# A change to a kernel

A Trainium2 kernel in Tile for eight cores. Each change is traced through the code before it is run; then its result is given, and at the end why.

## The inputs

From the reference program:

~~~python
kernel_name = 'mk_xattn_seq_d2_seqx_r4_a4f9e6'
~~~

The reference program's inputs, by name, type and shape, before any split over the cores:

~~~text
x: bfloat16 [2, 1024, 256]
ctx_1024: bfloat16 [2, 77, 256]
L0_xattn_Wq: bfloat16 [256, 256]
L0_xattn_bq: bfloat16 [256]
L0_xattn_Wk: bfloat16 [256, 256]
L0_xattn_bk: bfloat16 [256]
L0_xattn_Wv: bfloat16 [256, 256]
L0_xattn_bv: bfloat16 [256]
L1_xattn_sa_in_w: bfloat16 [768, 256]
L1_xattn_sa_in_b: bfloat16 [768]
L1_xattn_sa_out_w: bfloat16 [256, 256]
L1_xattn_sa_out_b: bfloat16 [256]
L1_xattn_ln1_g: bfloat16 [256]
L1_xattn_ln1_b: bfloat16 [256]
L1_xattn_cq_w: bfloat16 [256, 256]
L1_xattn_cq_b: bfloat16 [256]
L1_xattn_ck_w: bfloat16 [256, 256]
L1_xattn_ck_b: bfloat16 [256]
L1_xattn_cv_w: bfloat16 [256, 256]
L1_xattn_cv_b: bfloat16 [256]
L1_xattn_co_w: bfloat16 [256, 256]
L1_xattn_co_b: bfloat16 [256]
L1_xattn_ln2_g: bfloat16 [256]
L1_xattn_ln2_b: bfloat16 [256]
L1_xattn_w1: bfloat16 [1024, 256]
L1_xattn_b1: bfloat16 [1024]
L1_xattn_w2: bfloat16 [256, 1024]
L1_xattn_b2: bfloat16 [256]
L1_xattn_ln3_g: bfloat16 [256]
L1_xattn_ln3_b: bfloat16 [256]
~~~

## The kernel

This version passes the check below. Parts that the changes do not touch are left out, as marked.

~~~python
import functools
from concourse import mybir, bass
from concourse.masks import make_identity
from concourse.libnrt import (
    TRN2_NUM_CORES_PER_NODE,
    PhysicalAddress,
    get_dma_mask_from_physical,
    logical_to_physical_core_id,
)
from concourse.kernels.custom_comms.operand import DstId, remote_transfer
F32 = mybir.dt.float32
BF = mybir.dt.bfloat16
# ... lines 13 to 15 left out
AX = mybir.AxisListType
EN = mybir.EngineType
NODE = TRN2_NUM_CORES_PER_NODE
KC = 77
# ... lines 20 to 27 left out
def exchange_plan(node_id_4):
    phys_of = [logical_to_physical_core_id(lg, node_id_4, trn_type="TRN2") for lg in range(NODE)]
    progs = {}
    for lg, ps in enumerate(phys_of):
# ... lines 32 to 34 left out
        for x in (1, 2, 3):
# ... lines 36 to 41 left out
            writes.append((x - 1, pd, engines))
        progs[ps] = writes
    return progs
def kernel(tc, ins, outs):
    nc = tc.nc
    with (
        tc.sbuf_pool(name="cst", bufs=1) as cst,
        tc.sbuf_pool(name="pp", bufs=3) as pp,
        tc.sbuf_pool(name="sm", bufs=2) as sm,
# ... lines 51 to 53 left out
    ):
        xr = cst.tile([128, 2, 3, 528], BF, name="xr")
        every = cst.tile([128, 2, 8, 256], BF, name="every")
        with tc.collective(replica_groups=[list(range(8))], shared_outs=[xr[:], every[:]], sems=4) as cc:
            body(tc, nc, ins, outs, cst, pp, sm, psS, psO, psM, xr, every, cc)
def body(tc, nc, ins, outs, cst, pp, sm, psS, psO, psM, xr, every, cc):
    L0 = lambda n: ins["L0_xattn_" + n]
    L1 = lambda n: ins["L1_xattn_" + n]
    mtile = lambda shape, dt, nm: psM.tile(shape, dt, name=nm, tag="M")
    s2tile = lambda shape, dt, nm: psS.tile(shape, dt, name=nm, tag="S")
    otile = lambda: psO.tile([128, 16, 17], F32, name="O", tag="O")
# ... lines 65 to 68 left out
    x_sb = cst.tile([128, 2, 256], BF, name="x_sb")
    wq_n = cst.tile([128, 2, 256], BF, name="wq_n")
    ctx_sb = cst.tile([KC, 256], BF, name="ctx_sb")
# ... lines 72 to 78 left out
    nc.sync.dma_start(out=x_sb[:], in_=ins["x"][0].rearrange("(t p) d -> p t d", p=128))
# ... lines 80 to 97 left out
    b1r = cst.tile([4, 2, 128], BF, name="b1r")
    for i, ap in enumerate((L1("cq_b"), L1("ck_b"), sab[512:768], L1("ln2_g"), L1("ln2_b"), L1("ln3_g"), L1("ln3_b"))):
        nc.sync.dma_start(out=vB_[2 * i:2 * i + 2, :], in_=two(ap))
    for r, n in ((RSO, "sa_out_b"), (RCV, "cv_b"), (RCO, "co_b"), (RB2, "b2")):
        nc.sync.dma_start(out=rows[:, r, 0:256], in_=row1(L1(n)))
    nc.sync.dma_start(out=b1r[:], in_=L1("b1").rearrange("(f k m) -> k f m", f=2, k=4))
    sel4 = cst.tile([4, 4, 128], BF, name="sel4")
    dum = cst.tile([1, 1], F32, name="dum")
# ... lines 106 to 111 stand in the diff
    nc.vector.memset(wqM[:].bitcast(U32), 0)
    nc.vector.memset(rows[:, RZ, :], 0.0)
    nc.vector.memset(rows[:, RONE, :], 1.0)
    ones_c = cst.tile([128, 1], BF, name="ones_c")
    nc.vector.memset(ones_c[:], 1.0)
    vA0 = cst.tile([KC, 16, 17], BF, name="vA0")
    nc.vector.memset(vA0[:, :, 16:17], 1.0)
    kv = [cst.tile([128, 528], BF, name=f"kv{t}") for t in range(2)]
    kT_v = lambda ap: ap[:, 0:256].rearrange("p (h n) -> p h n", h=2)
    vA_v = lambda ap: ap[:, 256:528].rearrange("p (h e) -> p h e", e=17)
    for t in range(2):
        nc.vector.memset(vA_v(kv[t][:])[:, :, 16:17], 1.0)
    vA1 = cst.tile([KC, 16, 17], BF, name="vA1")
    nc.vector.memset(vA1[:, :, 16:17], 1.0)
    neghalf = cst.tile([128, 1], F32, name="neghalf")
    ebase = cst.tile([128, 1], F32, name="ebase")
    nc.vector.memset(neghalf[:], -0.5)
    nc.vector.memset(ebase[:], 1.2840254166877414)
    nc.gpsimd.dma_start(out=rows[:, RBV, 0:256], in_=row1(L0("bv")))
    nc.gpsimd.dma_start(out=vL_[4:6, :], in_=two(L1("ln1_g")))
    nc.gpsimd.dma_start(out=vL_[6:8, :], in_=two(L1("ln1_b")))
    nc.gpsimd.dma_start(out=vL_[0:4, :], in_=two(sab[0:512]))
    unpad = lambda ap: ap.rearrange("p (h e) -> p h e", e=16)
    par = lambda ap, e: ap.rearrange("p a (j e d) -> p a j e d", e=2, d=16)[:, :, :, e, :]
# ... lines 136 to 141 stand in the diff
        nc.vector.reduce_sum(mE[:], ident[:].rearrange("p (j e d) -> p e j d", e=2, d=16), axis=AX.XY)
        nc.vector.reduce_sum(m8[:], ident[:].rearrange("p (j d) -> p j d", j=8), axis=AX.X)
        nc.vector.reduce_sum(m32[:], ident[:].rearrange("p (j d) -> p j d", j=4), axis=AX.X)
        xT = cst.tile([128, 2, 2, 128], BF, name="xT")
        px = mtile([128, 2, 2, 128], BF, "px")
        for t in range(2):
            for c in range(2):
                nc.tensor.transpose(px[:, t, c, :], x_sb[:, t, c * 128:(c + 1) * 128], ident[:])
# ... lines 150 to 154 left out
        pvec = mtile([128, 4], BF, "pvec")
        nc.tensor.transpose(pvec[:], vA_[:], ident[0:4, 0:4])
        pc = mtile([128, 2, 128], BF, "pc")
        for c in range(2):
            nc.tensor.transpose(pc[:, c, 0:KC], ctx_sb[:, c * 128:(c + 1) * 128], ident[0:KC, 0:KC])
# ... lines 160 to 162 left out
        nc.vector.tensor_tensor(out=colQ[:], in0=colA[:, 0].unsqueeze(2).to_broadcast([128, 2, 2]),
                                in1=mE[:].unsqueeze(1).to_broadcast([128, 2, 2]), op=ALU.mult)
        ctxT = cst.tile([128, 2, KC], BF, name="ctxT")
        nc.scalar.copy(ctxT[:], pc[:, :, 0:KC])
# ... lines 167 to 171 left out
        def addcol(out, ps, cols, act):
            n = out.shape[1]
            if act:
                for g in range(n):
                    nc.scalar.activation(out[:, g, :], ps[:, g, :], AF.Identity, bias=cols[:, g:g + 1])
            else:
                nc.vector.tensor_tensor(out=out, in0=ps, in1=cols.unsqueeze(2).to_broadcast([128, n, out.shape[2]]), op=ALU.add)
# ... lines 179 to 181 left out
        kT0 = cst.tile([128, 2, KC], BF, name="kT0")
        pqs = [s2tile([128, 4, 128], F32, "pq") for t in range(2)]
        qproj(pqs[0], wqM, lambda c: xT[:, 0, c, :])
        addcol(q4(qT0[0]), pqs[0][:], flat(colQ[:]), False)
        pk = mtile([128, 2, KC], F32, "pk")
        for hf in range(2):
# ... lines 188 to 192 left out
        def scores(S, np_, kT, q, jp):
            for hf in range(2):
                for b in range(2):
                    c0 = b * 512 + hf * 256
                    r = slice(64 * jp + 32 * b, 64 * jp + 32 * b + 32)
                    nc.tensor.matmul(S[0:np_, c0:c0 + 256], lhsT=kT[r, hf, :],
                                     rhs=q[r, hf, :, :].rearrange("p e n -> p (e n)"),
                                     start=True, stop=True, tile_position=(64 * jp + 32 * b, 0))
        def pvmm(O, Pm, np_, vA, jp, start, last):
            for hf in range(2):
                for b in range(2):
                    for e in range(2):
                        h = 8 * hf + 4 * jp + 2 * b + e
                        c0 = b * 512 + hf * 256 + e * 128
                        nc.tensor.matmul(O[:, h, :], lhsT=Pm[0:np_, c0:c0 + 128], rhs=vA[:, h, :],
                                         start=start, stop=start or (last and hf + b + e == 3))
        def expu(S, np_):
            Pm = pp.tile([128, 1024], BF, name="Pm")
            nc.scalar.activation(Pm[0:np_, :], S[0:np_, :], AF.Exp, scale=0.25)
            return Pm
        def step(gen, n=1):
            for _ in range(n):
                if next(gen, "end") == "end":
                    return False
            return True
        ckT = cst.tile([128, 2, 256], BF, name="ckT")
        cvT = cst.tile([128, 2, 256], BF, name="cvT")
        soT = cst.tile([128, 2, 256], BF, name="soT")
        coT = cst.tile([128, 2, 256], BF, name="coT")
        w1T = cst.tile([128, 2, 1024], BF, name="w1T")
# ... lines 223 to 229 stand in the diff
        cbB = cst.tile([128, 2, 256], F32, name="cbB")
        x1 = cst.tile([128, 2, 256], F32, name="x1")
        def evac(out, in_, act):
            (nc.scalar.copy if act else nc.vector.tensor_copy)(out, in_)
        def fill(mk, n, w=512):
            f = mk([128, 512], F32, "fill")
            for _ in range(n):
                nc.tensor.matmul(f[:, 0:w], lhsT=ident[:], rhs=sa_n[:, 0:2, :].rearrange("p a n -> p (a n)")[:, 0:w], start=True, stop=True)
        def prep_sa():
            for c in range(2):
                pt = mtile([128, 6, 128], BF, "pt")
                for o in range(6):
                    nc.tensor.transpose(pt[:, o, :], sa_n[:, o, c * 128:(c + 1) * 128], ident[:])
                evac(saT[:, c, :], pt[:].rearrange("p a n -> p (a n)"), True)
                yield
            pvl = s2tile([128, 8], BF, "pvl")
            nc.tensor.transpose(pvl[:], vL_[:], ident[0:8, 0:8])
            nc.vector.tensor_copy(colL[:], pvl[:])
            yield
        def wT(nat, na, nd, out, act):
            k = max(1, 4 // na)
            for c0 in range(0, nd, k):
                kk = min(k, nd - c0)
                pt = mtile([128, kk, na, 128], BF, "pt")
                for c in range(kk):
                    for o in range(na):
                        nc.tensor.transpose(pt[:, c, o, :], nat[:, o, (c0 + c) * 128:(c0 + c + 1) * 128], ident[:])
                evac(out[:, c0:c0 + kk, :], pt[:].rearrange("p c a n -> p c (a n)"), act)
                yield
        def prep_a(act):
            yield from wT(cq_n, 2, 2, cqT, act)
            pvb = mtile([128, 14], BF, "pvecB")
# ... lines 262 to 268 stand in the diff
            for hf in range(2):
                for c in range(2):
                    nc.tensor.matmul(pk1[:, hf, :], lhsT=ckT[:, c, hf * 128:(hf + 1) * 128], rhs=ctxT[:, c, :], start=(c == 0), stop=(c == 1))
            nc.vector.tensor_tensor(out=kT1[:], in0=pk1[:], in1=colB[:, 2:4].unsqueeze(2).to_broadcast([128, 2, KC]), op=ALU.add)
            for hf in range(2):
                nc.gpsimd.tensor_tensor(out=bd[:, hf], in0=kT1[:, hf, :].unsqueeze(1).to_broadcast([128, 8, KC]),
                                        in1=m8[:].unsqueeze(2).to_broadcast([128, 8, KC]), op=ALU.mult)
            yield
            yield from wT(so_n, 2, 2, soT, act)
            pb = mtile([128, 256], F32, "prso")
            for c in range(2):
                nc.tensor.matmul(pb[:], lhsT=colBb[:, 4 + c:5 + c].to_broadcast([128, 128]), rhs=soT[:, c, :], start=(c == 0), stop=False)
            nc.tensor.matmul(pb[:], lhsT=rows[:, RONE, 0:128], rhs=rows[:, RSO, 0:256], start=False, stop=True)
            rsoB = cst.tile([128, 256], F32, name="rsoB")
            nc.vector.tensor_copy(rsoB[:], pb[:])
            yield
            pb = mtile([128, 2, 256], F32, "pbb")
            nc.tensor.matmul(pb[:, 0], lhsT=rows[:, RONE, 0:128], rhs=rows[:, RCO, 0:256], start=True, stop=True)
            nc.tensor.matmul(pb[:, 1], lhsT=rows[:, RONE, 0:128], rhs=rows[:, RB2, 0:256], start=True, stop=True)
            nc.vector.tensor_copy(cbB[:], pb[:])
            for t in range(2):
                nc.gpsimd.tensor_tensor(out=x1[:, t, :], in0=x1[:, t, :], in1=rsoB[:], op=ALU.add)
            yield
        def prep_b(act):
            yield from wT(cv_n, 2, 2, cvT, act)
            pv1 = mtile([KC, 256], F32, "pv1")
            for c in range(2):
                nc.tensor.matmul(pv1[:], lhsT=ctxT[:, c, :], rhs=cvT[:, c, :], start=(c == 0), stop=False)
            nc.tensor.matmul(pv1[:], lhsT=rows[:, RONE, 0:KC], rhs=rows[:, RCV, 0:256], start=False, stop=True)
            evac(vA1[:, :, 0:16], unpad(pv1[:]), act)
            yield
            yield from wT(co_n, 2, 2, coT, act)
        def prep_w():
            for c in range(2):
                for o0 in range(0, 8, 4):
                    pt = mtile([128, 4, 128], BF, "pt")
                    for o in range(4):
                        nc.tensor.transpose(pt[:, o, :], w1_n[:, o0 + o, c * 128:(c + 1) * 128], ident[:])
                    nc.vector.tensor_copy(w1T[:, c, o0 * 128:(o0 + 4) * 128], pt[:].rearrange("p a n -> p (a n)"))
                    yield
            yield from wT(w2_n, 2, 8, w2T, False)
        def prep_all():
            yield from prep_a(True)
            yield from prep_b(False)
            yield from prep_w()
        prep = prep_all()
# ... lines 315 to 318 left out
        def l0_S(i):
            t, jp = LU[i]
            Ss[i] = s2tile([128, 1024], F32, "S")
            scores(Ss[i], KC, kT0, qT0[t], jp)
        def l0_PV(i):
            t, jp = LU[i]
            pvmm(O0[t], Ps[i], KC, vA0, jp, True, False)
        l0_S(0)
        l0_S(1)
        Ps[0] = expu(Ss[0], KC)
        Ps[1] = expu(Ss[1], KC)
        pv = mtile([KC, 256], F32, "pv")
        nc.tensor.matmul(pv[:], lhsT=rows[:, RONE, 0:KC], rhs=rows[:, RBV, 0:256], start=True, stop=False)
        for c in range(2):
            nc.tensor.matmul(pv[:], lhsT=ctxT[:, c, :], rhs=wv[:, c, :], start=False, stop=(c == 1))
        nc.vector.tensor_copy(vA0[:, :, 0:16], unpad(pv[:]))
        l0_S(2)
        Ps[2] = expu(Ss[2], KC)
        l0_PV(0)
        l0_S(3)
        Ps[3] = expu(Ss[3], KC)
# ... lines 340 to 344 left out
        def recip(O, out):
            nc.vector.reciprocal(out, O[:, :, 16])
        def normalize(O, rc, out_ap):
            nc.vector.tensor_tensor(out=out_ap, in0=O[:, :, 0:16],
                                    in1=rc.unsqueeze(2).to_broadcast([128, 16, 16]), op=ALU.mult)
        def flag_a(sums):
            mx = sm.tile([128, 1], F32, name="mx")
            nc.vector.tensor_reduce(mx[:], sums, axis=AX.X, op=ALU.max)
            ind = sm.tile([128, 1], BF, name="ind")
            nc.vector.tensor_scalar(ind[:], mx[:], BIG, None, op0=ALU.is_gt)
            return ind
        def flag_b(ind, nm):
            pf = mtile([1, 1], F32, "pf")
            nc.tensor.matmul(pf[:], lhsT=ind[:], rhs=ones_c[:], start=True, stop=True)
            fl = cst.tile([1, 1], I32, name="fl_" + nm)
            nc.vector.tensor_copy(fl[:], pf[:])
            return fl
        def flag(sums, nm):
            return flag_b(flag_a(sums), nm)
        def load_flag(fl):
            return nc.values_load(fl[:], engines=[EN.PE, EN.DVE, EN.Pool, EN.SP, EN.Activation])
        def slow_attention(qsel, kTl, vAl, att):
            nk = len(kTl)
            kk = kTl[0].shape[2]
            halves = [range(k0, min(k0 + 4, nk)) for k0 in range(0, nk, 4)]
            for hf in range(2):
                with tc.For_i(0, 4, 1) as j:
                    for e in range(2):
                        qs = sm.tile([128, 128], BF, name="sl_q")
                        qsel(qs, hf, j, e)
                        Sl = []
                        m = sm.tile([128, 2], F32, name="sl_m")
                        for i, ks in enumerate(halves):
                            S = mtile([128, len(ks), kk], F32, "Sslow")
                            Sl.append(S)
                            for k in ks:
                                nc.tensor.matmul(S[:, k - ks[0], :], lhsT=qs[:], rhs=kTl[k][:, hf, :], start=True, stop=True)
                            nc.vector.tensor_reduce(m[:, i:i + 1], S[:], axis=AX.XY, op=ALU.max)
                        if len(halves) == 2:
                            nc.vector.tensor_tensor(out=m[:, 0:1], in0=m[:, 0:1], in1=m[:, 1:2], op=ALU.max)
                        d = sm.tile([128, nk, kk], F32, name="sl_d", tag="sl_d")
                        for i, ks in enumerate(halves):
                            nc.vector.tensor_scalar(d[:, ks[0]:ks[-1] + 1], Sl[i][:], m[:, 0:1], None, op0=ALU.subtract)
                        df = d[:].rearrange("p a b -> p (a b)")
                        Pq = sm.tile([128, nk, kk], BF, name="sl_p", tag="sl_p")
                        nc.gpsimd.tensor_tensor(out=Pq[:].rearrange("p a b -> p (a b)"), in0=ebase[:].to_broadcast([128, nk * kk]), in1=df, op=ALU.pow)
                        pt = mtile([128, nk, 128], BF, "sl_t")
                        for k in range(nk):
                            nc.tensor.transpose(pt[0:kk, k, :], Pq[:, k, :], ident[:])
                        PT = sm.tile([128, nk, 128], BF, name="sl_pt", tag="sl_pt")
                        nc.vector.tensor_copy(PT[0:kk], pt[0:kk])
                        po = mtile([128, 17], F32, "sl_o")
                        for k in range(nk):
                            nc.tensor.matmul(po[:], lhsT=PT[0:kk, k, :],
                                             rhs=vAl[k].rearrange("p (f a) d -> p f a d", f=8)[:, bass.ds(4 * hf + j, 1), e, :].rearrange("p f d -> p (f d)"),
                                             start=(k == 0), stop=(k == nk - 1))
                        rc = sm.tile([128, 1], F32, name="sl_rc")
                        nc.vector.reciprocal(rc[:], po[:, 16:17])
                        nc.vector.tensor_scalar(
                            att[:].rearrange("p (f a) d -> p f a d", f=8)[:, bass.ds(4 * hf + j, 1), e, :].rearrange("p f d -> p (f d)"),
                            po[:, 0:16], rc[:], None, op0=ALU.mult)
        def ln_bn(xin):
            st = sm.tile([128, 6], F32, name="st")
            nc.vector.bn_stats(st[:], xin)
            return st
        def ln_stats(xin):
            return ln_fin(ln_bn(xin))
        def ln_fin(st):
            ag = sm.tile([128, 2], F32, name="ag")
            nc.vector.bn_aggr(ag[:], st[:])
            rs = sm.tile([128, 1], F32, name="rs")
            ve = sm.tile([128, 1], F32, name="ve")
            nc.vector.tensor_scalar(ve[:], ag[:, 1:2], EPS, None, op0=ALU.add)
            nc.gpsimd.tensor_tensor(out=rs[:], in0=ve[:], in1=neghalf[:], op=ALU.pow)
            return ag, rs
        def ln_apply(xin, ag, rs):
            xh = sm.tile([128, 256], BF, name="xh")
            nc.vector.tensor_scalar(xh[:], xin, ag[:, 0:1], rs[:], op0=ALU.subtract, op1=ALU.mult)
            return xh
        def ln_transpose(mk, xh, gcol, bcol, outT, act_half):
            pts = [mk([128, 128], BF, "ptl") for c in range(2)] if act_half else [mk([128, 2, 128], BF, "ptl")]
            for c in range(2):
                nc.tensor.transpose(pts[c][:] if act_half else pts[0][:, c, :], xh[:, c * 128:(c + 1) * 128], ident[:])
            for c in range(2):
                src = pts[c][:] if act_half else pts[0][:, c, :]
                if c == 1 and act_half:
                    nc.scalar.activation(outT[:, c, :], src, AF.Identity, bias=bcol[:, c:c + 1], scale=gcol[:, c:c + 1])
                else:
                    nc.vector.tensor_scalar(outT[:, c, :], src, gcol[:, c:c + 1], bcol[:, c:c + 1], op0=ALU.mult, op1=ALU.add)
# ... lines 434 to 436 left out
        def l0_x1(t, att):
            nc.vector.tensor_tensor(out=x1[:, t, :], in0=att[:].rearrange("p h d -> p (h d)"), in1=x_sb[:, t, :], op=ALU.add)
            return ln_stats(x1[:, t, :])
        rcs = [cst.tile([128, 2, 16], F32, name=f"rcs0_{t}") for t in range(2)]
        atts = [cst.tile([128, 16, 16], F32, name=f"att0_{t}") for t in range(2)]
        fl = [None, None]
        lns = [None, None]
        def l0_norm(t):
            recip(O0[t], rcs[t][:, 0])
            normalize(O0[t], rcs[t][:, 0], atts[t][:])
        def l0_flag(t):
            nc.vector.tensor_copy(rcs[t][:, 1], O0[t][:, :, 16])
            return flag_a(rcs[t][:].rearrange("p a h -> p (a h)"))
        def l0_lt(t, xh, mk):
            for c in range(2):
                pt = mk([128, 128], BF, "ptl")
                nc.tensor.transpose(pt[:], xh[:, c * 128:(c + 1) * 128], ident[:])
                if c == 1 and t == 0:
                    nc.scalar.activation(xn1[t][:, c, :], pt[:], AF.Identity, bias=colL[:, 6 + c:7 + c], scale=colL[:, 4 + c:5 + c])
                else:
                    nc.vector.tensor_scalar(xn1[t][:, c, :], pt[:], colL[:, 4 + c:5 + c], colL[:, 6 + c:7 + c], op0=ALU.mult, op1=ALU.add)
        def l0_if(t):
            rv = load_flag(fl[t])
            with tc.If(rv > 0):
                att2 = sm.tile([128, 16, 16], F32, name="att2")
                slow_attention(lambda qs, hf, j, e: nc.vector.tensor_scalar(qs[:], q4(qT0[t])[:, 2 * hf + e, :], m32[:, bass.ds(j, 1)], None, op0=ALU.mult),
                               [kT0[:]], [vA0[:]], att2)
                ag, rs = l0_x1(t, att2)
                ln_transpose(mtile, ln_apply(x1[:, t, :], ag, rs), colL[:, 4:6], colL[:, 6:8], xn1[t], False)
        l0_norm(0)
        lns[0] = l0_x1(0, atts[0])
        l0_PV(3)
        step(psa)
        ind0 = l0_flag(0)
        step(prep, 2)
        xh0 = ln_apply(x1[:, 0, :], *lns[0])
        fl[0] = flag_b(ind0, "l0_0")
# ... lines 474 to 481 stand in the diff
                for slot, pd, eng in exchange_plan(arm.node_id_4 & 1)[arm.pa.phys]:
                    pa = PhysicalAddress.from_phys(pd)
                    trs.append(remote_transfer(
                        dst_ids=[DstId(rid=pa.rid, pnc=pa.pnc)], dma_engine_mask=eng, remote_sem=cc.sems[t].sem,
                        src=kv[t][:], dst=xr[:, t, slot, :]))
                cc.remote_dma_fused(trs)
            cc.wait_inc(cc.sems[t], 15, acquire=[xr[:, t]])
        class QKV:
            def __init__(self, t):
                self.t = t
                self.src = lambda c: xn1[t][:, c, :]
            def k(self):
                self.psk = mtile([128, 2, 128], F32, "pk")
                for hf in range(2):
                    for c in range(2):
                        nc.tensor.matmul(self.psk[:, hf, :], lhsT=saT[:, c, 256 + hf * 128:256 + (hf + 1) * 128], rhs=self.src(c), start=(c == 0), stop=(c == 1))
# ... lines 498 to 504 stand in the diff
                addcol(qb[t][:], psq[:], colL[:, 0:2], False)
            def qx(self, hf, nv):
                t = self.t
                for i in range(8):
                    if i < nv:
                        nc.vector.tensor_scalar(qM[t][:, hf, i, :], qb[t][:, hf, :], m8[:, i:i + 1], None, op0=ALU.mult)
                    else:
                        nc.scalar.mul(qM[t][:, hf, i, :], qb[t][:, hf, :], m8[:, i:i + 1])
            def v(self):
# ... lines 514 to 536 stand in the diff
        x3 = cst.tile([128, 2, 256], F32, name="x3")
        x2b = cst.tile([128, 2, 256], F32, name="x2b")
        x3b = cst.tile([128, 2, 256], F32, name="x3b")
        xn2 = [cst.tile([128, 2, 128], BF, name=f"xn2_{t}") for t in range(2)]
        q2 = [cst.tile([128, 2, 128], BF, name=f"q2_{t}") for t in range(2)]
        xn3 = [cst.tile([128, 2, 128], BF, name=f"xn3_{t}") for t in range(2)]
        yo = [cst.tile([128, 256], BF, name=f"yo_{t}") for t in range(2)]
        def outproj(mk, att, wTt, xin, xout, nf=0):
            af = att[:].rearrange("p h d -> p (h d)")
            pt = mk([128, 2, 128], BF, "pto")
            for c in range(2):
                nc.tensor.transpose(pt[:, c, :], af[:, c * 128:(c + 1) * 128], ident[:])
            aT = sm.tile([128, 2, 128], BF, name="aT")
            nc.vector.tensor_copy(aT[:], pt[:])
            yield
            py = mk([128, 256], F32, "py")
# ... lines 553 to 718 stand in the diff
            for f in range(8):
                nc.tensor.matmul(py[:], lhsT=hT[t][:, f, :], rhs=w2T[:, f, :], start=(f == 0), stop=(f == 7))
        def ffn3c(t, py):
            nc.vector.tensor_tensor(out=yo[t][:], in0=py[:], in1=x3b[:, t, :], op=ALU.add)
            cc.remote_dma_broadcast_einops(every[:, t], yo[t][:], remote_sem=cc.sems[2 + t], repeat="R p f -> S p R f")
            cc.wait_inc(cc.sems[2 + t], 16, acquire=[every[:, t]])
            of = outs[0].rearrange("b s d -> (b s) d").rearrange("(r t p) d -> p t r d", t=2, p=128)
            nc.sync.dma_start(out=of[:, t], in_=every[:, t])
        U = [(t, k, hf) for t in range(2) for k in (0, 2, 3, 4, 1, 5, 6, 7) for hf in range(2)]
        def S_of(i):
            t, k, hf = U[i]
            S = s2tile([128, 1024], F32, "S")
            for b in range(2):
                nc.tensor.matmul(S[:, 512 * b:512 * b + 512], lhsT=kTs[k][:, hf, :],
                                 rhs=qM[t][:, hf, 4 * b:4 * b + 4, :].rearrange("p i n -> p (i n)"), start=True, stop=True)
            return S
        S = {0: S_of(0)}
        P = {}
        posts = []
        def do_pv(i):
            t, k, hf = U[i]
            Pm = P.pop(i)
            for a in range(8):
                h = 8 * hf + a
# ... lines 743 to 761 stand in the diff
                zero_O(1)
# ... lines 763 to 797 stand in the diff
~~~

## The check

Each version is built for the chip and then run in the instruction-level simulator with its race detector on. The run must end, and the outputs must be finite and agree with the reference within bounds. A version can fail by a data race, a semaphore race, a deadlock, NaN or inf, wrong values, a read of memory that it has not written, or a refusal by the build. The simulator fills memory that was never written with NaN and refuses most reads of bytes that still belong to an earlier tile. Tile gives a tile its slot at its first write; tiles of one tag take their slots in the order in which the code first writes them, while other ready work may be reordered; a deadlock over slots is found when the kernel is built.

## Change 1, to the kernel above

~~~diff
--- before.py
+++ after.py
@@ -106,6 +106,7 @@
     nc.vector.memset(dum[:], 0.0)
     ident = cst.tile([128, 128], BF, name="ident")
     make_identity(nc, ident[:])
+    nident = cst.tile([128, 128], BF, name="nident")
     wqM = cst.tile([128, 2, 2, 2, 128], BF, name="wqM")
     saT = cst.tile([128, 2, 768], BF, name="saT")
     cqT = cst.tile([128, 2, 256], BF, name="cqT")
@@ -136,6 +137,7 @@
     with tc.manual_schedule(engines={EN.PE, EN.Activation, EN.DVE}):
         nc.scalar.activation(dum[:], dum[:], AF.Exp)
         nc.vector.tensor_copy(sel4[:], ident[0:4, 0:4].unsqueeze(2).to_broadcast([4, 4, 128]))
+        nc.vector.tensor_scalar(nident[:], ident[:], -1.0, None, op0=ALU.mult)
         mE = cst.tile([128, 2], F32, name="mE")
         m32 = cst.tile([128, 4], F32, name="m32")
         m8 = cst.tile([128, 8], F32, name="m8")
@@ -223,7 +225,6 @@
         w2T = cst.tile([128, 8, 256], BF, name="w2T")
         colL = cst.tile([128, 8], F32, name="colL")
         bd = cst.tile([128, 2, 8, KC], BF, name="bd")
-        colC = cst.tile([128, 2], F32, name="colC")
         colB = cst.tile([128, 14], F32, name="colB")
         colBb = cst.tile([128, 14], BF, name="colBb")
         kT1 = cst.tile([128, 2, KC], BF, name="kT1")
@@ -262,7 +263,6 @@
             nc.tensor.transpose(pvb[:], vB_[:], ident[0:14, 0:14])
             nc.vector.tensor_copy(colB[:], pvb[:])
             nc.vector.tensor_copy(colBb[:], pvb[:])
-            nc.vector.tensor_scalar(colC[:], colB[:, 0:2], -0.25, None, op0=ALU.mult)
             yield
             yield from wT(ck_n, 2, 2, ckT, act)
             pk1 = mtile([128, 2, KC], F32, "pk1")
@@ -474,8 +474,8 @@
         recip(O0[1], rcs[1][:, 0])
         l0_lt(0, xh0, s2tile)
         normalize(O0[1], rcs[1][:, 0], atts[1][:])
+        nc.vector.tensor_tensor(out=x1[:, 1, :], in0=atts[1][:].rearrange("p h d -> p (h d)"), in1=x_sb[:, 1, :], op=ALU.add)
         l0_if(0)
-        nc.vector.tensor_tensor(out=x1[:, 1, :], in0=atts[1][:].rearrange("p h d -> p (h d)"), in1=x_sb[:, 1, :], op=ALU.add)
         def send(t):
             for arm in tc.SwitchCoreId([EN.Pool], n=NODE if same else 4 * NODE):
                 trs = []
@@ -498,7 +498,7 @@
                 addcol(kT_v(kv[self.t][:]), self.psk[:], colL[:, 2:4], self.t == 0)
             def q(self):
                 t = self.t
-                psq = mtile([128, 2, 128], F32, "pq")
+                psq = (mtile if t else s2tile)([128, 2, 128], F32, "pq")
                 for hf in range(2):
                     for c in range(2):
                         nc.tensor.matmul(psq[:, hf, :], lhsT=saT[:, c, hf * 128:(hf + 1) * 128], rhs=self.src(c), start=(c == 0), stop=(c == 1))
@@ -514,23 +514,18 @@
                 psv = mtile([128, 256], F32, "pv")
                 for c in range(2):
                     nc.tensor.matmul(psv[:], lhsT=self.src(c), rhs=saT[:, c, 512:768], start=(c == 0), stop=(c == 1))
-                evac(vA_v(kv[self.t][:])[:, :, 0:16], unpad(psv[:]), self.t == 0)
+                evac(vA_v(kv[self.t][:])[:, :, 0:16], unpad(psv[:]), False)
                 send(self.t)
         O1 = [None, None]
         def zero_O(t):
             O1[t] = otile()
             nc.tensor.matmul(O1[t][:].rearrange("p h d -> p (h d)"), lhsT=rows[:, RZ, 0:128], rhs=rows[:, RZ, :], start=True, stop=False)
         p0 = QKV(0)
+        p0.k()
+        p0.v()
         p0.q()
-        p0.k()
         p0.qx(0, 6)
-        p0.v()
-        p0.qx(1, 6)
-        step(prep)
-        st1 = ln_bn(x1[:, 1, :])
-        lns[1] = ln_fin(st1)
-        ind1 = l0_flag(1)
-        zero_O(0)
+        lns[1] = ln_fin(ln_bn(x1[:, 1, :]))
         kTs = [kT_v(kv[t][:]) for t in range(2)] + [kT_v(xr[:, t, s, :]) for t in range(2) for s in range(3)]
         vAs = [vA_v(kv[t][:]) for t in range(2)] + [vA_v(xr[:, t, s, :]) for t in range(2) for s in range(3)]
         x2 = cst.tile([128, 2, 256], F32, name="x2")
@@ -553,166 +548,136 @@
             for c in range(2):
                 nc.tensor.matmul(py[:], lhsT=aT[:, c, :], rhs=wTt[:, c, :], start=(c == 0), stop=(c == 1))
             nc.vector.tensor_tensor(out=xout, in0=py[:], in1=xin, op=ALU.add)
-        def sa_tail(mk, t, sums, att, hold):
-            yield from outproj(mk, att, soT, x1[:, t, :], x2[:, t, :])
-            ag, rs = ln_stats(x2[:, t, :])
-            nc.gpsimd.tensor_tensor(out=x2b[:, t, :], in0=x2[:, t, :], in1=cbB[:, 0], op=ALU.add)
+        def tail(mk, t, att, wTt, xin, xout, xoutb, bias, lc, outT, sums, hold, spl=True):
+            split = t == 1 and spl
+            yield from outproj(mk, att, wTt, xin, xout)
+            ag, rs = ln_stats(xout)
+            nc.gpsimd.tensor_tensor(out=xoutb, in0=xout, in1=bias, op=ALU.add)
             if sums is not None:
                 ind = flag_a(sums)
             yield
             if sums is not None:
-                hold.append(flag_b(ind, f"sa_{t}"))
-            xh = ln_apply(x2[:, t, :], ag, rs)
-            yield
-            ln_transpose(mk, xh, colB[:, 6:8], colB[:, 8:10], xn2[t], t == 1 and sums is not None)
-            yield
+                hold.append(flag_b(ind, f"tail_{lc}_{t}"))
+            xh = ln_apply(xout, ag, rs)
+            yield
+            ln_transpose(mk, xh, colB[:, lc:lc + 2], colB[:, lc + 2:lc + 4], outT, split)
+            yield
+        def sa_tail(mk, t, att, sums, hold, split=True):
+            yield from tail(mk, t, att, soT, x1[:, t, :], x2[:, t, :], x2b[:, t, :], cbB[:, 0], 6, xn2[t], sums, hold, split)
+        def ca_tail(mk, t, att, sums, hold):
+            yield from tail(mk, t, att, coT, x2b[:, t, :], x3[:, t, :], x3b[:, t, :], cbB[:, 1], 10, xn3[t], sums, hold)
+        def attend(O):
+            sums = sm.tile([128, 2, 16], F32, name="sums")
+            recip(O, sums[:, 0])
+            att = sm.tile([128, 16, 16], BF, name="attb")
+            normalize(O, sums[:, 0], att[:])
+            return att, sums
         def post(t):
-            mk = mtile if t == 0 else s2tile
-            sums = sm.tile([128, 2, 16], F32, name="sums")
-            recip(O1[t], sums[:, 0])
-            att = sm.tile([128, 16, 16], BF, name="attb")
-            normalize(O1[t], sums[:, 0], att[:])
+            mk = mtile
+            att, sums = attend(O1[t])
             nc.vector.tensor_copy(sums[:, 1], O1[t][:, :, 16])
+            sums = sums[:].rearrange("p a h -> p (a h)")
             yield
             hold = []
-            yield from sa_tail(mk, t, sums[:].rearrange("p a h -> p (a h)"), att, hold)
+            yield from sa_tail(mk, t, att, sums, hold)
             rv = load_flag(hold[0])
             with tc.If(rv > 0):
                 att2 = sm.tile([128, 16, 16], BF, name="att2b", tag="attb")
                 slow_attention(lambda qs, hf, j, e: nc.vector.tensor_copy(qs[:], qM[t][:, hf].rearrange("p (j e) n -> p j e n", e=2)[:, bass.ds(j, 1), e, :].rearrange("p j n -> p (j n)")),
                                kTs, vAs, att2)
-                for _ in sa_tail(mtile, t, None, att2, None):
+                for _ in sa_tail(mtile, t, att2, None, None, False):
                     pass
-            P2 = sm.tile([128, 4, 4 * KC], BF, name="P2")
+            pss = [mk([128, 128], F32, "pq2") for _ in range(2)]
+            for hf in range(2):
+                for c in range(2):
+                    nc.tensor.matmul(pss[hf][:], lhsT=cqT[:, c, hf * 128:(hf + 1) * 128], rhs=xn2[t][:, c, :], start=(c == 0), stop=(c == 1))
+            for hf in range(2):
+                if t and hf:
+                    nc.scalar.activation(q2[t][:, hf, :], pss[hf][:], AF.Identity, bias=colB[:, hf:hf + 1])
+                else:
+                    nc.vector.tensor_scalar(q2[t][:, hf, :], pss[hf][:], colB[:, hf:hf + 1], None, op0=ALU.add)
+            yield
             O2 = otile()
-            def q2proj():
-                pss = [mk([128, 128], F32, "pq2") for _ in range(2)] if t else [mk([128, 2, 128], F32, "pq2")]
-                for hf in range(2):
-                    for c in range(2):
-                        nc.tensor.matmul(pss[hf][:] if t else pss[0][:, hf, :], lhsT=cqT[:, c, hf * 128:(hf + 1) * 128], rhs=xn2[t][:, c, :], start=(c == 0), stop=(c == 1))
-                for hf in range(2):
-                    src = pss[hf][:] if t else pss[0][:, hf, :]
-                    if t and hf:
-                        nc.scalar.activation(q2[t][:, hf, :], src, AF.Identity, bias=colC[:, hf:hf + 1], scale=-0.25)
-                    else:
-                        nc.vector.tensor_scalar(q2[t][:, hf, :], src, colB[:, hf:hf + 1], -0.25, op0=ALU.add, op1=ALU.mult)
-            def scm(S, q):
-                nc.tensor.matmul(S[:] if t == 0 else S, lhsT=q2[t][:, q // 2, :],
+            S2, T2, P2, m2 = {}, {}, {}, {}
+            def sc(q):
+                if t == 0:
+                    S2[q] = mk([128, 4 * KC], F32, "S2")[:]
+                elif q % 2 == 0:
+                    pair = s2tile([128, 2, 512], F32, "S2")
+                    S2[q], S2[q + 1] = pair[:, 0, 0:4 * KC], pair[:, 1, 0:4 * KC]
+                nc.tensor.matmul(S2[q], lhsT=q2[t][:, q // 2, :],
                                  rhs=bd[:, q // 2, 4 * (q % 2):4 * (q % 2) + 4].rearrange("p h k -> p (h k)"), start=True, stop=True)
-            def mx(S):
-                m = sm.tile([128, 4], F32, name="m")
-                nc.vector.tensor_reduce(m[:], S[:].rearrange("p (h k) -> p h k", h=4), axis=AX.X, op=ALU.min)
-                return m
-            def sub(S, m):
-                d = sm.tile([128, 4, KC], F32, name="d")
-                nc.vector.tensor_tensor(out=d[:], in0=S[:].rearrange("p (h k) -> p h k", h=4),
-                                        in1=m[:].unsqueeze(2).to_broadcast([128, 4, KC]), op=ALU.subtract)
-                return d
-            def ex(q, d):
-                nc.scalar.activation(P2[:, q, :], d[:].rearrange("p h k -> p (h k)"), AF.Exp, scale=-1.0)
-            def exh(q, S, m):
+            def mx(q):
+                m2[q] = sm.tile([128, 4], BF, name=f"m2_{q}")
+                nc.vector.tensor_reduce(m2[q][:], S2[q].rearrange("p (h k) -> p h k", h=4), axis=AX.X, op=ALU.max)
+            def sT(q):
+                T2[q] = mk([KC, 512], F32, "T2")
                 for j in range(4):
-                    nc.scalar.activation(P2[:, q, j * KC:(j + 1) * KC], S[:, j * KC:(j + 1) * KC], AF.Exp, scale=-1.0, bias=m[:, j:j + 1])
-            def tr(q):
-                pt = mk([KC, 4, 128], BF, "ptp") if t == 0 else mtile([KC, 4, 128], BF, "ptp")
-                for j in range(4):
-                    nc.tensor.transpose(pt[:, j, :], P2[:, q, j * KC:(j + 1) * KC], ident[:])
-                PT = sm.tile([KC, 4, 128], BF, name="PT")
-                nc.vector.tensor_copy(PT[:], pt[:])
-                return PT
-            def pvh(q, PT):
+                    o = T2[q][:, j * 128:(j + 1) * 128]
+                    nc.tensor.matmul(o, lhsT=bd[:, q // 2, 4 * (q % 2) + j, :], rhs=q2[t][:, q // 2, :], start=True, stop=False)
+                    nc.tensor.matmul(o, lhsT=m2[q][:, j:j + 1].to_broadcast([128, KC]), rhs=nident[:], start=False, stop=True)
+            def ex(q):
+                P2[q] = sm.tile([KC, 512], BF, name="P2")
+                nc.scalar.activation(P2[q][:], T2[q][:], AF.Exp, scale=0.25)
+            def pvh(q):
                 for j in range(4):
                     h = 4 * q + j
-                    nc.tensor.matmul(O2[:, h, :], lhsT=PT[:, j, :], rhs=vA1[:, h, :], start=True, stop=True)
+                    nc.tensor.matmul(O2[:, h, :], lhsT=P2[q][:, j * 128:(j + 1) * 128], rhs=vA1[:, h, :], start=True, stop=True)
             if t == 0:
-                d = {}
-                def sc(q):
-                    S = mk([128, 4 * KC], F32, "S2")
-                    scm(S, q)
-                    d[q] = sub(S, mx(S))
-                q2proj()
+                for q in range(4):
+                    if q == 0:
+                        sc(0)
+                        mx(0)
+                        yield
+                    else:
+                        pvh(q - 1)
+                    sT(q)
+                    if q < 3:
+                        sc(q + 1)
+                        mx(q + 1)
+                    yield
+                    ex(q)
+                    yield
+                pvh(3)
                 yield
+            else:
                 sc(0)
-                yield
                 sc(1)
-                yield
-                ex(0, d[0])
+                mx(0)
+                mx(1)
                 sc(2)
-                yield
-                ex(1, d[1])
-                p0 = tr(0)
                 sc(3)
-                yield
-                ex(2, d[2])
-                p1 = tr(1)
-                pvh(0, p0)
-                yield
-                ex(3, d[3])
-                p2 = tr(2)
-                pvh(1, p1)
-                yield
-                p3 = tr(3)
-                pvh(2, p2)
-                yield
-                pvh(3, p3)
-            else:
-                q2proj()
-                yield
-                Sq = [(s2tile if q < 2 else mtile)([128, 4 * KC], F32, "S2")[:] for q in range(4)]
-                for q in range(4):
-                    scm(Sq[q], q)
-                def grp(q):
-                    m = mx(Sq[q])
-                    if q % 2 == 0:
-                        exh(q, Sq[q], m)
-                    else:
-                        ex(q, sub(Sq[q], m))
-                def tr1(q):
-                    pt = s2tile([KC, 4, 128], BF, "ptp")
-                    for j in range(4):
-                        nc.tensor.transpose(pt[:, j, :], P2[:, q, j * KC:(j + 1) * KC], ident[:])
-                    PT = sm.tile([KC, 4, 128], BF, name="PT")
-                    evac(PT[:], pt[:], q in (1, 2))
-                    return PT
-                grp(0)
-                grp(1)
-                pa = tr1(0)
-                grp(2)
-                pb = tr1(1)
-                pvh(0, pa)
-                grp(3)
-                pa = tr1(2)
-                pvh(1, pb)
-                pb = tr1(3)
-                pvh(2, pa)
-                pvh(3, pb)
+                mx(2)
+                mx(3)
+                sT(0)
+                ex(0)
+                sT(1)
+                ex(1)
+                sT(2)
+                ex(2)
+                pvh(0)
+                sT(3)
+                ex(3)
+                pvh(1)
+                pvh(2)
+                pvh(3)
                 nc.scalar.activation(dum[:], dum[:], AF.Gelu)
-            rc2 = sm.tile([128, 16], F32, name="rc2")
-            recip(O2, rc2[:])
-            att = sm.tile([128, 16, 16], BF, name="attb")
-            normalize(O2, rc2[:], att[:])
-            yield
-            yield from outproj(mk, att, coT, x2b[:, t, :], x3[:, t, :])
-            ag, rs = ln_stats(x3[:, t, :])
-            nc.gpsimd.tensor_tensor(out=x3b[:, t, :], in0=x3[:, t, :], in1=cbB[:, 1], op=ALU.add)
-            yield
-            xh = ln_apply(x3[:, t, :], ag, rs)
-            yield
-            ln_transpose(mk, xh, colB[:, 10:12], colB[:, 12:14], xn3[t], t == 1)
-            yield
+            att, _ = attend(O2)
+            yield
+            yield from ca_tail(mk, t, att, None, None)
         hT = [cst.tile([128, 8, 128], BF, name=f"hT_{t}") for t in range(2)]
         def ffn0(mk):
-            phs = [mk([128, 512], F32, "ph") for _ in range(2)]
+            ph = mk([128, 2, 512], F32, "ph")
             for f2 in range(2):
-                nc.tensor.matmul(phs[f2][:], lhsT=b1r[:, f2, :], rhs=sel4[:].rearrange("p a n -> p (a n)"), start=True, stop=False)
-            return phs
-        def ffn1(t, phs):
-            for f in range(8):
+                nc.tensor.matmul(ph[:, f2, :], lhsT=b1r[:, f2, :], rhs=sel4[:].rearrange("p a n -> p (a n)"), start=True, stop=False)
+            return [ph[:, 0, :], ph[:, 1, :]]
+        def ffn1(t, phs, f2):
+            for f in range(4 * f2, 4 * f2 + 4):
                 for c in range(2):
                     nc.tensor.matmul(phs[f // 4][:, (f % 4) * 128:(f % 4 + 1) * 128], lhsT=w1T[:, c, f * 128:(f + 1) * 128], rhs=xn3[t][:, c, :], start=False, stop=(c == 1 and f % 4 == 3))
         def ffn2(t, phs):
             for f2 in range(2):
-                nc.scalar.activation(hT[t][:, 4 * f2:4 * f2 + 4, :].rearrange("p a n -> p (a n)"), phs[f2][:], AF.Gelu)
+                nc.scalar.activation(hT[t][:, 4 * f2:4 * f2 + 4, :].rearrange("p a n -> p (a n)"), phs[f2], AF.Gelu)
         def ffn3a(mk):
             return mk([128, 256], F32, "pyf")
         def ffn3b(t, py):
@@ -743,19 +708,23 @@
                 nc.tensor.matmul(O1[t][:, h, :], lhsT=Pm[:, a * 128:(a + 1) * 128], rhs=vAs[k][:, h, :],
                                  start=False, stop=(i in (15, 31) and a == 7))
         p1 = QKV(1)
-        for i in range(32):
-            if i == 1:
-                xh1 = ln_apply(x1[:, 1, :], *lns[1])
-                fl[1] = flag_b(ind1, "l0_1")
+        xh1 = ln_apply(x1[:, 1, :], *lns[1])
+        P[0] = expu(S.pop(0), 128)
+        l0_lt(1, xh1, mtile)
+        ind1 = l0_flag(1)
+        p0.qx(1, 6)
+        S[1] = S_of(1)
+        P[1] = expu(S.pop(1), 128)
+        fl[1] = flag_b(ind1, "l0_1")
+        l0_if(1)
+        p1.k()
+        p1.v()
+        p1.q()
+        zero_O(0)
+        do_pv(0)
+        for i in range(2, 32):
             if i == 2:
-                l0_lt(1, xh1, mtile)
-            if i == 3:
-                l0_if(1)
-                p1.k()
-            if i == 4:
-                p1.v()
-            if i == 5:
-                p1.q()
+                S[2] = S_of(2)
             if i in (6, 7):
                 p1.qx(i - 6, 8)
             if i == 15:
@@ -763,35 +732,42 @@
             if i + 1 < 32:
                 S[i + 1] = S_of(i + 1)
             P[i] = expu(S.pop(i), 128)
-            if i >= 1:
-                do_pv(i - 1)
-                if i - 1 == 15:
-                    posts.append(post(0))
+            do_pv(i - 1)
+            if i - 1 == 15:
+                posts.append(post(0))
             if posts:
-                step(posts[0], 2 if i >= 22 else 1)
-            elif i > 3:
+                step(posts[0])
+            else:
                 step(prep, 2 if i in (8, 10, 12, 14) else 1)
-        do_pv(31)
         while step(prep):
             pass
-        while step(posts[0]):
-            pass
+        do_pv(31)
+        q0 = posts[0]
         p1 = post(1)
         step(p1)
-        ph0 = ffn0(mtile)
-        ffn1(0, ph0)
+        step(q0)
+        for n in range(6):
+            step(p1)
+            step(q0, 2)
+        step(p1)
+        while step(q0):
+            pass
+        step(p1)
+        ph0 = ffn0(s2tile)
+        ffn1(0, ph0, 0)
+        ffn1(0, ph0, 1)
         ffn2(0, ph0)
-        nc.scalar.activation(dum[:], dum[:], AF.Exp)
-        step(p1, 2)
+        step(p1)
         py0 = ffn3a(mtile)
         ffn3b(0, py0)
-        step(p1, 2)
+        step(p1)
         ffn3c(0, py0)
         while step(p1):
             pass
-        ph1 = ffn0(mtile)
-        ffn1(1, ph1)
+        ph1 = ffn0(s2tile)
+        ffn1(1, ph1, 0)
+        ffn1(1, ph1, 1)
         ffn2(1, ph1)
-        py1 = ffn3a(s2tile)
+        py1 = ffn3a(mtile)
         ffn3b(1, py1)
         ffn3c(1, py1)
~~~

### Trace

1. The hunks, in order.
 - `nident` [128,128] BF in `cst`, written on DVE as ident * -1.0.
 - `colC` goes, both tile and write.
 - The `x1[:, 1, :]` add moves ahead of `l0_if(0)`.
 - `psq` takes tag S for t=0, and the `v` evacuation moves to DVE.
 - The `p0` calls are reordered; `qx(1,6)`, `step(prep)`, `l0_flag(1)` and `zero_O(0)` move later.
 - `tail` and `attend` are merged helpers, and `post` uses `mtile` for both t.
 - Cross attention now computes transposed scores in `T2`, with tags S2, T2, m2_q, P2.
 - `ffn0` uses one two-bank tile, and `ffn1` gets an f2 argument.
 - The main loop starts at 2, and the epilogue interleaves `q0` and `p1`.

2. PSUM slots. The pool lines are left out. The old code held two S tiles together (`Sq`, q<2), two M tiles together, and two O tiles. S is 4 KiB = 2 banks and M and O are one bank each, so 2·2+2+2 = 8 banks: two slots per tag. The `sm` pool has bufs=2 and `pp` bufs=3.

3. `nident` is written on DVE before any `sT`, which comes much later. Its source `ident` is made by `make_identity` and is already used. bf16 in, bf16 out, all SBUF: legal.

4. Does anything still read `colC`? The only reader was the old `q2proj`, now gone. The new `q2` adds `colB[:, hf:hf+1]` with no -0.25, and `ex` uses `scale=0.25`. The old path was exp(-(min-shifted of -0.25q·k)), the same function. The scale agrees.

5. Are the transposed scores right? For q=3, j=2: `bd[:, 1, 6, :]` is [128,77] and `q2[t][:, 1, :]` is [128,128], so `o` is [77,128], head 8+6=14, and `pvh` uses h = 4·3+2 = 14. The second matmul has lhsT[p,k]=m2[p,j] and rhs = -I, giving -m2[n,j] at every key k: the row maximum of query n. m2 is rounded to bf16, but one value serves all keys, so it cancels in the sum column of `vA1`. The exponent exceeds 0 only by rounding, so no overflow appears at ordinary score sizes.

6. Accumulation flags in `T2`: one bank of 512 fp32. Each j does start=True and then start=False before the next j starts. The Trainium skill's PSUM page says `first_mm` clears a whole bank's bits, not data; earlier groups are closed by then, so their data stay. `O2` slices are single start/stop matmuls. No group is cut.

7. `m2` is a DVE max into BF. For a reduction such as this one, a low-precision guard concerns accumulation, and max selects rather than sums. How the builder words that check is not printed, so this remains a residual risk.

8. First trips of the new prologue. `p0.k` writes kv[0] keys, and `p0.v` writes values and then sends: the payload is complete. `S_of(0)` is (t0,k0,hf0) and needs qM[0] hf 0, which `qx(0,6)` writes (six on DVE, two on ACT). `S_of(1)` needs hf 1, and `p0.qx(1,6)` stands just above it. `S[2]` is made at i=2 by the added `if`. `U[8]` uses k=1, written by `p1.k()` before the loop. `qM[1]` comes at i=6,7, and `S_of(16)` at i=15.

9. Is prep complete before `post(0)` reads soT, cbB, cqT and bd? Yields: `prep_a` 1+1+1+1+1+1+1 = 7, `prep_b` 3, `prep_w` 4+4 = 8: 18 in all. Steps: 2 from `step(prep, 2)`, then i=2..15 gives 14, plus 4 doubles: 20. Prep is finished at i=15, while `posts` begins at i=16. The removed single step is made up by i=2,3.

10. The x1 += rsoB in prep is step 7, that is i=6. The statistics of x1[:,1], `xh1` and `l0_if(1)` all come before the loop. The early x1[:,1] add reads `atts[1]`, normalised one line above; `l0_if(0)` touches only t=0. Nothing is read twice-biased.

11. O slots: O0[0] is finished at `l0_flag(0)` and O0[1] at `l0_flag(1)`, both before `zero_O(0)`. At i=15 `zero_O(1)` takes the second. `O2` of t=0 is first written at `pvh(0)`, after O1[0] was read by `attend`. `O2` of t=1 follows `attend(O1[1])`. Never three.

12. Segments of `post(0)`: 1 attend; 2–5 tail; 6 If and q2; 7 sc0; 8 sT0, sc1; 9 ex0; through 16 pvh3; 17 attend; 18–21 tail. The loop i=16..31 runs 1–16. Then p1 does 1, q0 does 17, p1 2, q0 18–19, p1 3, q0 20–21, p1 4, q0 ends, p1 5, 6, 7. So p1's large chunk (segment 7) runs after q0 ended and meets no foreign T2 or P2.

13. Does P2 with two slots hang in that chunk? `ex(0) ex(1) ex(2)` stand before `pvh(0)` in code. ACT's ex(2) needs P2[0] freed by PE's `pvh(0)`. PE order is sT0, sT1, sT2, pvh0, sT3, pvh1: sT2 needs only T2[0] freed by ex(0), and pvh0 needs only ex(0). So pvh0 runs, ex(2) proceeds, sT3 takes T2[1] freed by ex(1), pvh1 frees P2[1] for ex(3). The per-engine orders contain no cycle.

14. M slots at the tightest spot: `py0` is held while p1 segment 11 does the split `ln_transpose` with two tiles. PE transposes pts[0], DVE evacuates it without needing pts[1], and pts[1] takes that slot. DVE's `ffn3c` reader of py0 comes later and is not needed. For t=0, T2 plus S2 make two, and S2 is freed by `mx` in the same segment. `pss` likewise drains one tile at a time on DVE.

15. `sm` tags: sums, attb, ag, rs, xh have at most one tile live per generator, two in all. In the If, att2b joins at most one attb. P[0] and P[1] plus P[2] make three in `pp`, and `do_pv(0)` precedes P[2].

16. `ffn0`: each half of `ph` is one bank with one start, and `ffn1` accumulates with start=False. S is free by then. `w1T` is ready by step 9, and xn3[0] by q0's segment 21. For S2 pairs, each half sits in its own bank and only columns 0:308 are read, all of them written.

17. Cross-core order: `send(0)` depends on nothing received and `send(1)` only on local work, so the waits can be met. Semaphore counts are untouched.

18. Nothing found stops it. The riskiest new access is ex(2)'s third P2 tile over two slots, closed by `pvh(0)` on PE needing only ex(0). The bf16 max output is the remaining build risk. The forecast is a pass.

Verdict before the run: it passes the check (chance of passing: 80 in 100).

### Result

The version passed the check.

## Why change 1 passed

A near version produced NaN or inf:

~~~text
concourse.bass_interp.WorkerFailure: Worker process crashed during simulation: 1 (exit code 1), 4 (exit code 1)
Worker 1 raised bass_rust.NonfiniteError: dt.float32@S2_2332_set:[[512, 77], [1, 512]]_acted has 1 nonfinite elements, 0.002536525974025974%
(The other workers' errors are in this exception's `raised`, and on stderr.)
~~~

From that version to this one (the hunks that bear on the fault; 5 others are left out):

~~~diff
--- before.py
+++ after.py
@@ -107,4 +107,5 @@
     ident = cst.tile([128, 128], BF, name="ident")
     make_identity(nc, ident[:])
+    nident = cst.tile([128, 128], BF, name="nident")
     wqM = cst.tile([128, 2, 2, 2, 128], BF, name="wqM")
     saT = cst.tile([128, 2, 768], BF, name="saT")
@@ -137,4 +138,5 @@
         nc.scalar.activation(dum[:], dum[:], AF.Exp)
         nc.vector.tensor_copy(sel4[:], ident[0:4, 0:4].unsqueeze(2).to_broadcast([4, 4, 128]))
+        nc.vector.tensor_scalar(nident[:], ident[:], -1.0, None, op0=ALU.mult)
         mE = cst.tile([128, 2], F32, name="mE")
         m32 = cst.tile([128, 4], F32, name="m32")
@@ -596,48 +599,71 @@
             yield
             O2 = otile()
-            S2, P2 = {}, {}
+            S2, T2, P2, m2 = {}, {}, {}, {}
             def sc(q):
-                S2[q] = (s2tile if t and q == 2 else mk)([KC, 512], F32, "S2")
+                if t == 0:
+                    S2[q] = mk([128, 4 * KC], F32, "S2")[:]
+                elif q % 2 == 0:
+                    pair = s2tile([128, 2, 512], F32, "S2")
+                    S2[q], S2[q + 1] = pair[:, 0, 0:4 * KC], pair[:, 1, 0:4 * KC]
+                nc.tensor.matmul(S2[q], lhsT=q2[t][:, q // 2, :],
+                                 rhs=bd[:, q // 2, 4 * (q % 2):4 * (q % 2) + 4].rearrange("p h k -> p (h k)"), start=True, stop=True)
+            def mx(q):
+                m2[q] = sm.tile([128, 4], BF, name=f"m2_{q}")
+                nc.vector.tensor_reduce(m2[q][:], S2[q].rearrange("p (h k) -> p h k", h=4), axis=AX.X, op=ALU.max)
+            def sT(q):
+                T2[q] = mk([KC, 512], F32, "T2")
                 for j in range(4):
-                    nc.tensor.matmul(S2[q][:, j * 128:(j + 1) * 128], lhsT=bd[:, q // 2, 4 * (q % 2) + j, :], rhs=q2[t][:, q // 2, :], start=True, stop=True)
+                    o = T2[q][:, j * 128:(j + 1) * 128]
+                    nc.tensor.matmul(o, lhsT=bd[:, q // 2, 4 * (q % 2) + j, :], rhs=q2[t][:, q // 2, :], start=True, stop=False)
+                    nc.tensor.matmul(o, lhsT=m2[q][:, j:j + 1].to_broadcast([128, KC]), rhs=nident[:], start=False, stop=True)
             def ex(q):
                 P2[q] = sm.tile([KC, 512], BF, name="P2")
-                nc.scalar.activation(P2[q][:], S2[q][:], AF.Exp, scale=0.25)
+                nc.scalar.activation(P2[q][:], T2[q][:], AF.Exp, scale=0.25)
             def pvh(q):
                 for j in range(4):
                     h = 4 * q + j
                     nc.tensor.matmul(O2[:, h, :], lhsT=P2[q][:, j * 128:(j + 1) * 128], rhs=vA1[:, h, :], start=True, stop=True)
-            sc(0)
-            sc(1)
-            yield
-            ex(0)
-            yield
-            pvh(0)
-            sc(2)
-            ex(1)
-            yield
-            pvh(1)
-            sc(3)
-            ex(2)
-            yield
-            pvh(2)
-            ex(3)
-            yield
-            pvh(3)
-            if t:
+            if t == 0:
+                for q in range(4):
+                    if q == 0:
+                        sc(0)
+                        mx(0)
+                        yield
+                    else:
+                        pvh(q - 1)
+                    sT(q)
+                    if q < 3:
+                        sc(q + 1)
+                        mx(q + 1)
+                    yield
+                    ex(q)
+                    yield
+                pvh(3)
+                yield
+            else:
+                sc(0)
+                sc(1)
+                mx(0)
+                mx(1)
+                sc(2)
+                sc(3)
+                mx(2)
+                mx(3)
+                sT(0)
+                ex(0)
+                sT(1)
+                ex(1)
+                sT(2)
+                ex(2)
+                pvh(0)
+                sT(3)
+                ex(3)
+                pvh(1)
+                pvh(2)
+                pvh(3)
                 nc.scalar.activation(dum[:], dum[:], AF.Gelu)
-            yield
-            att, sums = attend(O2)
-            yield
-            hold = []
-            yield from ca_tail(mk, t, att, sums, hold)
-            rv = load_flag(hold[0])
-            with tc.If(rv > 0):
-                att2 = sm.tile([128, 16, 16], BF, name="att2b", tag="attb")
-                slow_attention(lambda qs, hf, j, e: nc.vector.tensor_scalar(qs[:], q2[t][:, hf, :], m8[:].rearrange("p (j e) -> p j e", e=2)[:, bass.ds(j, 1), e], None, op0=ALU.mult),
-                               [kT1[:]], [vA1[:]], att2)
-                for _ in ca_tail(mtile, t, att2, None, None):
-                    pass
-            yield
+            att, _ = attend(O2)
+            yield
+            yield from ca_tail(mk, t, att, None, None)
         hT = [cst.tile([128, 8, 128], BF, name=f"hT_{t}") for t in range(2)]
         def ffn0(mk):
~~~

The place most easily broken is the transposed cross-attention Exp. A query's keys then lie along the partitions and its maximum differs from column to column, so `ex(q)` cannot take it as a per-partition bias.

The near version exponentiated raw scores: `nc.scalar.activation(P2[q][:], S2[q][:], AF.Exp, scale=0.25)`. Its message names fp32 `S2`, 77 by 512, "acted", with one nonfinite element. One in 39,424 is the printed 0.002536525974%. An unshifted score therefore overflowed. The flag and `slow_attention` there came only after that Exp, so they could not prevent it. Which head and query overflowed is not printed.

In this version `mx(q)` takes each query's maximum from untransposed scores. `sT` then adds `lhsT=m2[q][:, j:j + 1].to_broadcast([128, KC])` against `rhs=nident[:]` with `start=False`, so `T2` holds score minus maximum before `ex` reads it. The rounded maximum is the same for all keys of a query and cancels in the normalisation.

The deciding rules are arithmetic in the code and the message's refusal of nonfinite values. The PSUM skill page adds that a matmul without `first_mm` accumulates where the bit is set. Each `o` slice is opened and closed before the next start.

On a chip. No chip run of this version is shown, and a pass in the simulator leaves that open.

The trace in hindsight. The forecast was right. Step 5 decided it: the second matmul gives "-m2[n,j] at every key k", so "no overflow appears at ordinary score sizes". Step 18 ranked P2's slots as the riskiest access instead, yet the near run failed at the unshifted Exp.

Step 9 is false in "Prep is finished at i=15". Two steps before the loop, one each at i=2 to 7, then 2, 1, 2, 1, 2, 1, 2 at i=8 to 14 make 19. The 18th yield and the end both fall at i=14.

Step 1 is false in calling S2 and T2 tags: they are names, and `mtile` and `s2tile` give those tiles tag M or S, which is why step 14 has to count them together. Step 14's "drains one tile at a time on DVE" holds for `pss` only at t=0; at t=1 the second half is drained by `nc.scalar.activation`.

Step 2's two slots per tag rest on left-out pool lines.

The pass settles step 7's doubt that the build might refuse a bf16 max output, and shows that slots suffice.

To carry over. When attention scores are produced transposed and can overflow the Exp unshifted, check that each query's maximum is subtracted before the Exp. A fallback chosen afterwards does not prevent a nonfinite value that the simulator refuses.
